# A change to a kernel

A Trainium2 kernel in raw Bass. Each change is traced through the code before it is run; then its result is given, and at the end why.

## The inputs

From the reference program:

~~~python
kernel_name = 'mk_prb_d1_jaxref_r8_b5fa3d'
~~~

The reference program's inputs, by name, type and shape:

~~~text
L0_attn_x: float32 [16, 256, 256]
L0_attn_gamma: float32 [256]
L0_attn_beta: float32 [256]
L0_attn_W1: float32 [128, 256]
L0_attn_b1: float32 [128]
L0_attn_W2: float32 [64, 128]
L0_attn_b2: float32 [64]
L0_attn_W3: float32 [1, 64]
L0_attn_b3: float32 [1]
L0_attn_Wqkv: float32 [192, 256]
L0_attn_bqkv: float32 [192]
L0_attn_Wout: float32 [256, 64]
L0_attn_bout: float32 [256]
L0_ffn_router: float32 [256, 8]
L0_ffn_w_up_gate: float32 [8, 256, 352]
L0_ffn_w_down: float32 [8, 176, 256]
L0_ffn_shared_w_up_gate: float32 [256, 1408]
L0_ffn_shared_w_down: float32 [704, 256]
~~~

## The kernel

This version passes the check below. Parts that the changes do not touch are left out, as marked.

~~~python
import concourse.bass as bass
from concourse import mybir
from contextlib import ExitStack
def lsn_attention_moe_block(
    nc: bass.Bass,
    x_d: bass.AP,
    gamma_d: bass.AP,
    beta_d: bass.AP,
    w1t_d: bass.AP,
    b1_d: bass.AP,
    w2t_d: bass.AP,
    b2_d: bass.AP,
# ... lines 13 to 24 left out
):
    f32 = mybir.dt.float32
    u32 = mybir.dt.uint32
    ALU = mybir.AluOpType
    ACT = mybir.ActivationFunctionType
    AX = mybir.AxisListType.X
    ds = bass.ds
    P = 128
    NB, S, D = x_d.shape
    DC = D // P
    NT = NB * S // P
    HALVES = S // P
    F1, G2 = w2t_d.shape
    KD = woutt_d.shape[0]
    HEADS, HD = 32, KD // 32
    TOPK = max(1, int(S * 0.1))
    ROUNDS = (TOPK + 7) // 8
    EPS = 1e-5
    SCALE = float(HD) ** -0.5
    E = router_d.shape[1]
    TOKENS = NB * S
    CAP = -(-TOKENS * 2 * 5 // (E * 4))
    SLOTS = E * CAP
# ... lines 48 to 52 left out
    UNIT = 4
    STEP_ROWS = 2 * UNIT
    STEPS = P // STEP_ROWS
# ... lines 56 to 66 left out
    slot_dram = nc.dram_tensor("slot_inputs", (SLOTS, D), f32, kind="Internal").ap()
    yslot_dram = nc.dram_tensor("slot_outputs", (SLOTS, D), f32, kind="Internal").ap()
    ctx = ExitStack()
    with ctx:
        def sb(name, shape, dt=f32):
            return ctx.enter_context(nc.sbuf_tensor(name, shape, dt))
        def sem(name):
            return ctx.enter_context(nc.semaphore(name))
        xn1 = sb("xn1", [P, NT, D])
        xT1 = sb("xT1", [P, DC, TOKENS])
        qao = sb("qao", [P, NT, KD])
# ... lines 78 to 88 left out
        bqkv = sb("bqkv", [P, 3 * KD])
        bout = sb("bout", [P, D])
        ident = sb("ident", [P, P])
        earlier = sb("earlier", [P, P])
        ones = sb("ones", [P, P])
        iota8 = sb("iota8", [P, E])
        batch_row = sb("batch_row", [P, NB])
# ... lines 96 to 102 stand in the diff
            at = taken[0]
            taken[0] = at + n
            assert taken[0] <= ARENA
            view = arena[:, at:at + n]
            if len(dims) == 1:
                return view.rearrange("p (a b) -> p a b", a=dims[0])
            if len(dims) == 2:
                return view.rearrange("p (a b c) -> p a b c", a=dims[0], b=dims[1])
# ... lines 111 to 126 stand in the diff
        gidx = sb("gidx", [P, 2, ROUNDS * 8], u32)
        smax = sb("smax", [P, HEADS])
# ... lines 129 to 135 stand in the diff
        xn2T = part(DC * S, DC)
        kvs = part(HALVES * 2 * KD, HALVES)
        stats = part(2 * HALVES * 6, 2, HALVES)
        mv = part(2 * HALVES * 2, 2, HALVES)
# ... lines 140 to 149 stand in the diff
        eden = part(NT)
        hot = [part(NT * E, NT) for _ in range(2)]
        hots = part(NT * E, NT)
        filled = part(NT * E, NT)
        base = part(NT * E, NT)
        hotpos = [part(NT * E, NT) for _ in range(2)]
        pos = part(NT * 2, NT)
        posc = part(NT * 2, NT)
# ... lines 158 to 164 stand in the diff
        wdn = [part(2 * D, 2) for _ in range(2)]
        xTe = [part(DC * 256, DC) for _ in range(2)]
        sge = [part(2 * 256, 2) for _ in range(2)]
        hTe = [part(2 * 256, 2) for _ in range(2)]
# ... lines 169 to 174 stand in the diff
        aoT = part(512)
        ys = part(CT * 2 * D, CT, 2)
# ... lines 177 to 190 stand in the diff
        def ps2_before(s):
            if s >= PS2:
                return s - PS2
            return max(x for x in range(BSTEPS) if x % PS2 == s) - BSTEPS
        def ps_sim(h):
            return ps[:, 6 + h, 0:S]
# ... lines 197 to 208 left out
        ln_step = sem("ln_step")
        rstd_ready = sem("rstd_ready")
        t1_ready = sem("t1_ready")
        t2_ready = sem("t2_ready")
        xT1s_ready = sem("xT1s_ready")
        xn2T_ready = sem("xn2T_ready")
        h_ready = sem("h_ready")
        h_saved = sem("h_saved")
# ... lines 217 to 223 stand in the diff
        hot_ready = sem("hot_ready")
        dlog_ready = sem("dlog_ready")
        exp_routed = sem("exp_routed")
        counts_ready = sem("counts_ready")
        route_done = sem("route_done")
        scattered = sem("scattered")
# ... lines 230 to 233 left out
        l3_done = sem("l3_done")
        sim_copied = sem("sim_copied")
        diag_cleared = sem("diag_cleared")
        topk_step = sem("topk_step")
# ... lines 238 to 240 left out
        attn_step = sem("attn_step")
# ... lines 242 to 262 left out
        resid_loaded = sem("resid_loaded")
        resid_ready = sem("resid_ready")
# ... lines 265 to 275 stand in the diff
        GROUPS = STEPS // 2
        def dve_rows(s):
            return 6 if s % STEPS < 4 else 5
        passed = {name: sem(f"{name}_passed") for name in ("dve", "pe", "pool")}
        def wait_alone(eng, name, what, value):
            eng.wait_ge(what, value)
            eng.sem_inc(passed[name], 1)
        block = ctx.enter_context(nc.Block())
        @block.sync
        def _(sp):
            sp.dma_start(xn1[:, 0:HALVES, :], x_t[:, 0:HALVES, :]).then_inc(x_first_loaded, 16)
            for s in started:
                sp.sem_inc(s, START)
# ... lines 289 to 302 left out
            ):
                sp.dma_start(dst, src).then_inc(consts_loaded, 16)
            sp.wait_ge(made, 1)
            sp.dma_start(w3win[0:G2, 32:33], w3_d.rearrange("o g -> g o")).then_inc(consts_loaded, 16)
            sp.dma_start(w3win[G2:2 * G2, 34:35], w3_d.rearrange("o g -> g o")).then_inc(consts_loaded, 16)
            rest = NT - HALVES
            for i in range(3):
                a, b = HALVES + rest * i // 3, HALVES + rest * (i + 1) // 3
                sp.dma_start(xn1[:, a:b, :], x_t[:, a:b, :]).then_inc(x_rest_loaded, 16)
            sp.wait_ge(made, 2)
            zv = slot_dram.rearrange("(k p n) d -> k p (n d)", k=5, p=P)
            for k in range(5):
                sp.dma_start(zv[k], zeros).then_inc(slots_zeroed, 16)
            with sp.Fori(0, NB) as b:
# ... lines 317 to 323 stand in the diff
                  .then_inc(xe_loaded[i], 16)
                sp.dma_start(wug[i], wug_d[ds(e, 1), :, :].rearrange("o (c p) m -> p (o c) m", p=P))\
                  .then_inc(we_loaded[i], 16)
                sp.dma_start(wdn[i][0:IM], wdn_d[ds(e, 1), :, :].rearrange("o (m p) d -> p (o m) d", p=IM))\
                  .then_inc(we_loaded[i], 16)
            def store_expert(e, i, last_group):
                sp.wait_ge(down_copied, START + last_group)
# ... lines 331 to 334 left out
            sp.dma_start(swug, swug_d.rearrange("(c p) m -> p c m", p=P)).then_inc(shared_loaded, 16)
            full = J // P
            sp.dma_start(swdn[:, 0:full, :], swdn_d[0:full * P, :].rearrange("(c p) d -> p c d", p=P))\
              .then_inc(shared_loaded, 16)
            sp.dma_start(swdn[0:J - full * P, full, :], swdn_d[full * P:J, :]).then_inc(shared_loaded, 16)
            with sp.Fori(0, E // 2 - 1) as j:
                for i in range(2):
                    sp.wait_ge(down_done, j * GB + GPE * (i + 1))
                    load_expert(j * 2 + (2 + i), i)
# ... lines 344 to 349 stand in the diff
            load_resid(0)
            with sp.Fori(0, NCH - 1) as c:
                load_resid(c + 1)
                sp.dma_start(out_t[:, ds(c * CT, CT), :], fin).then_inc(out_stored, 16)
            sp.wait_ge(comb_step, START + NCH * CS)
            sp.dma_start(out_t[:, (NCH - 1) * CT:NCH * CT, :], fin).then_inc(out_stored, 16)
            sp.wait_ge(out_stored, START + 16 * NCH)
        @block.gpsimd
        def _(pool):
            nc.gpsimd.memset(w3win[:, :], 0.0).then_inc(made, 1)
            nc.gpsimd.memset(zeros, 0.0).then_inc(made, 1)
            nc.gpsimd.memset(ident[:, :], 0.0).then_inc(made, 1)
            nc.gpsimd.memset(earlier[:, :], 1.0).then_inc(made, 1)
            nc.gpsimd.memset(ones[:, :], 1.0).then_inc(made, 1)
# ... lines 364 to 367 left out
            nc.gpsimd.affine_select(out=earlier[:, :], in_=earlier[:, :], compare_op=ALU.is_gt, fill=0.0, base=0,
                                    pattern=[[1, P]], channel_multiplier=-1).then_inc(made, 1)
            nc.gpsimd.iota(iota8[:, :], pattern=[[1, E]], base=0, channel_multiplier=0,
                           allow_small_or_imprecise_dtypes=True).then_inc(made, 1)
            nc.gpsimd.iota(batch_row[:, :], pattern=[[S, NB]], base=0, channel_multiplier=0,
# ... lines 373 to 393 stand in the diff
                                        pattern=[[-1, S]], channel_multiplier=1).then_inc(diag_cleared, 1)
                if not first:
                    wait_alone(pool, "pool", attn_step, (t - 1) * AS)
                for r in range(TOPK):
                    if r % 8 == 0:
                        wait_alone(pool, "pool", idx_ready, t * ROUNDS + (r // 8 + 1))
                    pool.indirect_dma_start(
# ... lines 401 to 415 stand in the diff
                pool.wait_ge(comb_step, START + c * CS)
                pool.wait_ge(aoT_done, START + c)
                nc.gpsimd.tensor_copy(aos, qao[:, ds(c * CT, CT), :]).then_inc(ao_fetched, 1)
                nc.gpsimd.tensor_copy(ysidx[:, :, :], slot_get[:, ds(c * CT, CT), :]).then_inc(ysidx_ready, 1)
                wait_alone(pool, "pool", ysidx_ready, c + 1)
                for n in range(CT):
                    for k in range(2):
                        pool.indirect_dma_start(
                            out=ys[:, n, k, :], out_offset=None, in_=yslot_dram,
                            in_offset=bass.IndirectOffsetOnAxis(ap=ysidx[:, n, k:k + 1], axis=0)).then_inc(ys_gathered, 16)
                pool.wait_ge(resid_loaded, c * 16 + 16)
                nc.gpsimd.tensor_tensor(resid, resid, xn1[:, ds(c * CT, CT), :], ALU.add).then_inc(resid_ready, 1)
                pool.wait_ge(resid_ready, c * 2 + 1)
                nc.gpsimd.tensor_tensor(resid, resid, bout[:, :].unsqueeze(1).to_broadcast([P, CT, D]), ALU.add)\
                    .then_inc(resid_ready, 1)
        @block.tensor
        def _(pe):
# ... lines 433 to 440 stand in the diff
                last.then_inc(t1_ready, 1)
                pe.wait_ge(ln_step, START + b * LN + LN)
                pe.wait_ge(xn2T_ready, START + b * DC)
                for h in range(HALVES):
                    for c in range(DC):
                        last = nc.tensor.transpose(ps_t2[:, c, h * P:(h + 1) * P], xn2s[:, h, c * P:(c + 1) * P], ident[:, :])
                last.then_inc(t2_ready, 1)
                pe.wait_ge(xT1s_ready, START + b + 1)
                pe.wait_ge(qkv_saved, START + b * 3)
# ... lines 450 to 453 left out
                pe.wait_ge(xn2T_ready, START + b * DC + DC)
                pe.wait_ge(h_saved, START + b * 2)
# ... lines 456 to 458 left out
                for h in range(HALVES):
                    for c in range(DC):
# ... lines 461 to 473 stand in the diff
                if not (first and s < PS2):
                    pe.wait_ge(r2_done, b * BSTEPS + (ps2_before(s) + 1))
# ... lines 476 to 480 left out
            def layer3(steps, s):
                pe.wait_ge(r2_done, steps)
                q, h = s % STEPS // 2, s // STEPS
                for a in range(2):
                    for c in range(4):
                        at = 32 - (UNIT * q + a)
                        last = nc.tensor.matmul(ps_sim(h)[32 * c:32 * c + 32, :], w3win[:, at:at + 32],
                                                r2[:, (s - 1 + c // 2) % R2, 512 * (c % 2) + a * S:512 * (c % 2) + (a + 1) * S],
                                                start=(q == 0 and a == 0), stop=(q == GROUPS - 1 and a == 1))
                last.then_inc(l3_done, 1)
# ... lines 491 to 496 stand in the diff
                        if s % STEPS == 3 and not first:
                            pe.wait_ge(sim_copied, b * HALVES + (s // STEPS - 1))
                        layer3(b * BSTEPS + (s - 1), s - 2)
            pair_batch(0, True)
            with pe.Fori(1, NB) as b:
# ... lines 502 to 548 left out
            pe.wait_ge(down_copied, START + GB * (E // 2))
# ... lines 550 to 574 left out
        def step_rows(s):
            return [32 * (2 * (s % 2) + k // UNIT) + UNIT * (s % STEPS // 2) + k % UNIT for k in range(STEP_ROWS)]
        @block.scalar
        def _(act):
            act.wait_ge(consts_loaded, CONSTS)
# ... lines 580 to 587 stand in the diff
                                         bias=beta[:, c:c + 1]).then_inc(xn2T_ready, 1)
# ... lines 589 to 601 stand in the diff
                    act.wait_ge(l2_done, b * BSTEPS + (s - R1 + 1))
                rows = step_rows(s)
                for k in range(dve_rows(s), STEP_ROWS):
                    at = b * S + ((s // STEPS) * P + rows[k])
                    last = nc.scalar.activation(r1[:, s % R1, k, :], hneg[:, ds(b * S, S)], ACT.Relu, bias=hb[:, ds(at, 1)])
                last.then_inc(r1_act, 1)
            def relu2(steps, s, wait_group):
                act.wait_ge(l2_done, steps)
                if wait_group is not None:
                    act.wait_ge(l3_done, wait_group)
                nc.scalar.activation(r2[:, s % R2, :].rearrange("p (u n) -> p u n", u=2), ps_l2(s), ACT.Relu, bias=b2[:, 0:1]).then_inc(r2_done, 1)
# ... lines 613 to 619 stand in the diff
                nc.scalar.activation(sc, sc, ACT.Exp, scale=SCALE).then_inc(exp_ready, 1)
            def pair_batch(b, first):
# ... lines 622 to 627 stand in the diff
                        relu2(b * BSTEPS + s, (s - 1) % BSTEPS, None if first and s - 1 < R2 else b * (BSTEPS // 2) + ((s - 1) // 2 - 1))
                    if s % STEPS == 10 and not first:
                        exp_scores(b * HALVES + (h - 2))
            pair_batch(0, True)
            with act.Fori(1, NB) as b:
# ... lines 633 to 648 stand in the diff
                        copy_xt(j, g + 1)
                    act.wait_ge(gu_done, j * GB + (g + 1))
# ... lines 651 to 656 stand in the diff
                    act.wait_ge(sgu_done, c * JC + (m + 1))
                    if m >= 2:
                        act.wait_ge(smul_done, c * JC + (m - 1))
                    nc.scalar.activation(sgs[m % 2][0:w], ps[0:w, 2 * (m % 2), :], ACT.Silu).then_inc(ssilu_done, 1)
                act.wait_ge(aoT_done, START + c + 1)
                act.wait_ge(sdown_done, START + c * CT)
# ... lines 663 to 759 stand in the diff
                    dve.wait_ge(l2_done, b * BSTEPS + (s - R1 + 1))
            def relu1_rows(b, s, ks):
                rows = step_rows(s)
                for k in ks:
                    at = b * S + ((s // STEPS) * P + rows[k])
# ... lines 765 to 771 stand in the diff
                else:
                    wait_alone(dve, "dve", topk_step, t * TS + 3 * r)
                nc.vector.max(top8[:, r, :], zs[r]).then_inc(topk_step, 1)
            def topk_find(t, r):
                wait_alone(dve, "dve", topk_step, t * TS + (3 * r + 1))
                if r < ROUNDS - 1:
                    nc.vector.match_replace(zs[r + 1], top8[:, r, :], zs[r], LOWEST).then_inc(topk_step, 1)
                nc.vector.max_index(idx8[:, r, :], top8[:, r, :], zs[r]).then_inc(topk_step, 1)
            def topk_rows(t, h, b, r):
                dve.wait_ge(topk_step, t * TS + min(3 * r + 3, TS))
                nc.vector.tensor_scalar(gidx[:, h, 8 * r:8 * r + 8], idx8[:, r, :], batch_row[:, ds(b, 1)], None, ALU.add)\
                    .then_inc(idx_ready, 1)
            def attention(t, h, a):
                n = t * AS
                if a == 0:
                    dve.wait_ge(prod_ready, t + 1)
                    nc.vector.tensor_tensor(sc.rearrange("p r h -> p (r h)"),
                                            prod.rearrange("p r (h d) -> p (r h) d", d=2)[:, :, 0],
                                            prod.rearrange("p r (h d) -> p (r h) d", d=2)[:, :, 1], ALU.add).then_inc(attn_step, 1)
                elif a == 1:
                    dve.wait_ge(attn_step, n + 1)
                    nc.vector.tensor_reduce(smax[:, :], sc.rearrange("p r h -> p h r"), AX, ALU.max).then_inc(attn_step, 1)
                elif a == 2:
                    dve.wait_ge(attn_step, n + 2)
                    nc.vector.tensor_tensor(sc, sc, smax[:, :].unsqueeze(1).to_broadcast([P, TOPK, HEADS]), ALU.subtract)\
                        .then_inc(attn_step, 1)
                elif a == 3:
                    dve.wait_ge(exp_ready, t + 1)
                    nc.vector.tensor_reduce(sden[:, :], sc.rearrange("p r h -> p h r"), AX, ALU.add).then_inc(attn_step, 1)
                elif a == 4:
                    dve.wait_ge(attn_step, n + 4)
                    nc.vector.reciprocal(srec[:, :], sden[:, :]).then_inc(attn_step, 1)
                elif a == 5:
                    nc.vector.tensor_tensor(pv.rearrange("p r (h d) -> p r h d", d=2),
                                            kvg[:, h, :, KD:2 * KD].rearrange("p r (h d) -> p r h d", d=2),
                                            sc.unsqueeze(3).to_broadcast([P, TOPK, HEADS, 2]), ALU.mult).then_inc(attn_step, 1)
                elif a == 6:
                    dve.wait_ge(attn_step, n + 6)
                    nc.vector.tensor_reduce(aosum[:, :], pv.rearrange("p r k -> p k r"), AX, ALU.add).then_inc(attn_step, 1)
                elif a == 7:
                    dve.wait_ge(attn_step, n + 7)
                    nc.vector.tensor_tensor(qao[:, ds(t, 1), :].rearrange("p o (h d) -> p (o h) d", d=2),
                                            aosum[:, :].rearrange("p (h d) -> p h d", d=2),
                                            srec[:, :].unsqueeze(2).to_broadcast([P, HEADS, 2]), ALU.mult).then_inc(attn_step, 1)
            AT = {7: (0,), 8: (1,), 9: (2,), 13: (3,), 14: (4, 5), 15: (6, 7)}
            TOP = 6
            def pair_batch(b, first):
                for s in range(BSTEPS):
                    h, s16 = s // STEPS, s % STEPS
                    r = s16 - TOP
# ... lines 822 to 827 stand in the diff
                        topk_max(prev, r)
                    if topk and r:
                        topk_rows(prev, 1 - h, prev_b, r - 1)
                    for a in () if first else AT.get(s16, ()):
                        attention(b * HALVES + (h - 2), h, a)
# ... lines 833 to 836 left out
            with dve.Fori(1, NB) as b:
                pair_batch(b, False)
            for r in range(ROUNDS):
# ... lines 840 to 848 stand in the diff
                if g >= 2:
                    dve.wait_ge(down_done, j * GB + (g - 1))
                nc.vector.tensor_tensor(hTe[g % 2][0:IM], sge[g % 2][0:IM], ps_up(g), ALU.mult).then_inc(mul_done, 1)
            def copy_down(j, g):
                i = g // GPE
                dve.wait_ge(down_done, j * GB + (g + 1))
                if g % GPE == 0:
# ... lines 856 to 867 stand in the diff
                    w = min(P, J - m * P)
                    dve.wait_ge(ssilu_done, c * JC + (m + 1))
                    nc.vector.tensor_tensor(hTs[0:w, m, :], sgs[m % 2][0:w], ps[0:w, 2 * (m % 2) + 1, :], ALU.mult)\
# ... lines 871 to 878 left out
                for n in range(CT):
                    dve.wait_ge(comb_step, START + c * CS + (n + 1))
                    nc.vector.scalar_tensor_tensor(fin[:, n, :], ys[:, n, 1, :], route_w[:, ds(c * CT + n, 1), 1:2].rearrange("p a b -> p (a b)"),
                                                   fin[:, n, :], ALU.mult, ALU.add).then_inc(comb_step, 1)
                dve.wait_ge(resid_ready, c * 2 + 2)
                for n in range(CT):
                    dve.wait_ge(comb_step, START + c * CS + (CT + n + 1))
                    nc.vector.tensor_tensor(fin[:, n, :], fin[:, n, :], resid[:, n, :], ALU.add).then_inc(comb_step, 1)
# ... lines 887 to 912 left out
~~~

## The check

Each version is built for the chip and then run in the instruction-level simulator with its race detector on. The run must end, and the outputs must be finite and agree with the reference within bounds. A version can fail by a data race, a semaphore race, a deadlock, NaN or inf, wrong values, a read of memory that it has not written, or a refusal by the build. The simulator fills memory that was never written with NaN and refuses most reads of bytes that still belong to an earlier tile.

## Change 1, to the kernel above

~~~diff
--- before.py
+++ after.py
@@ -96,7 +96,7 @@
         route_w = sb("route_w", [P, NT, 2])
         slot_get = sb("slot_get", [P, NT, 2], u32)
         slot_put = sb("slot_put", [P, NT * 2], u32)
-        ARENA = 31700
+        ARENA = 31392
         arena = sb("arena", [P, ARENA])
         taken = [0]
         def part(n, *dims):
@@ -111,16 +111,16 @@
             return view
         hneg = part(TOKENS)
         hb = part(TOKENS)
-        pair_base = taken[0]
+        rows_base = taken[0]
         r1 = part(R1 * STEP_ROWS * S, R1, STEP_ROWS)
         r2 = part(R2 * 2 * 512, R2)
+        attn_base = taken[0]
         kvg = part(2 * TOPK * 2 * KD, 2, TOPK)
         prod = part(TOPK * KD, TOPK)
         sc = part(TOPK * HEADS, TOPK)
         pv = part(TOPK * KD, TOPK)
         z0 = part(S)
         z1 = part(S)
-        z2 = part(S)
         pair_end = taken[0]
         top8 = sb("top8", [P, ROUNDS, 8])
         idx8 = sb("idx8", [P, ROUNDS, 8], u32)
@@ -129,7 +129,7 @@
         sden = sb("sden", [P, HEADS])
         srec = sb("srec", [P, HEADS])
         aosum = sb("aosum", [P, KD])
-        taken[0] = pair_base
+        taken[0] = rows_base
         xn1s = part(HALVES * D, HALVES)
         xn2s = part(HALVES * D, HALVES)
         xT1s = part(DC * S, DC)
@@ -140,10 +140,12 @@
         veps = part(2 * HALVES, 2)
         rstd = part(2 * HALVES, 2)
         neg_half = part(HALVES)
+        zeros = part(SLOTS // P * D // 5)
+        assert taken[0] <= attn_base
+        taken[0] = attn_base + TOPK * 2 * KD
         logits = part(NT * E, NT)
-        zeros = part(SLOTS // P * D // 5)
         best = part(NT * E, NT)
-        besti = sb("besti", [P, NT, E], u32)
+        besti = part(NT * E, NT).bitcast(u32)
         expert = part(NT * 2, NT)
         dlog = part(NT)
         edlog = part(NT)
@@ -158,7 +160,7 @@
         slotf = part(NT * 2, NT)
         over = part(NT * 2, NT)
         valid = part(NT * 2, NT)
-        assert taken[0] <= pair_end
+        assert taken[0] <= attn_base + 2 * TOPK * 2 * KD
         taken[0] = 0
         xe = [part(NPE * D, NPE) for _ in range(2)]
         wug = [part(DC * 2 * I, DC) for _ in range(2)]
@@ -169,6 +171,8 @@
         oute = [part(NPE * D, NPE) for _ in range(2)]
         swug = part(DC * 2 * J, DC)
         swdn = part(JC * D, JC)
+        assert taken[0] <= attn_base
+        taken[0] = attn_base
         sgs = [part(512) for _ in range(2)]
         hTs = part(JC * 512, JC)
         aos = part(CT * KD, CT)
@@ -177,14 +181,16 @@
         resid = part(CT * D, CT)
         fin = part(CT * D, CT)
         ysidx = sb("ysidx", [P, CT, 2], u32)
+        xstage = sb("xstage", [P, HALVES, D])
+        istage = sb("istage", [P, HALVES * 2], u32)
         ps = ctx.enter_context(nc.psum_tensor("ps", [P, 8, 512], f32))
         ps_t1 = ps[:, 0, :].rearrange("p (c s) -> p c s", c=DC)
         ps_t2 = ps[:, 1, :].rearrange("p (c s) -> p c s", c=DC)
         ps_h = ps[:, 2, 0:S]
         ps_qkv = ps[:, 3, :].rearrange("p (h n) -> p h n", h=HALVES)
         ps_logit = ps[:, 4, 0:HALVES * E].rearrange("p (h n) -> p h n", h=HALVES)
-        ps_before = ps[:, 5, 0:NT * E].rearrange("p (t e) -> p t e", e=E)
-        ps_count = ps[:, 6, 0:NT * E].rearrange("p (t e) -> p t e", e=E)
+        ps_before = ps[:, 7, 0:NT * E].rearrange("p (t e) -> p t e", e=E)
+        ps_count = ps[:, 7, NT * E:2 * NT * E].rearrange("p (t e) -> p t e", e=E)
         PS2 = 3
         def ps_l2(s):
             return ps[:, 2 * (s % PS2):2 * (s % PS2) + 2, :]
@@ -217,7 +223,7 @@
         qkv_ready = sem("qkv_ready")
         qkv_saved = sem("qkv_saved")
         kv_stored = sem("kv_stored")
-        xn1_kept = sem("xn1_kept")
+        staged = sem("staged")
         xT1_kept = sem("xT1_kept")
         slots_zeroed = sem("slots_zeroed")
         route_step = sem("route_step")
@@ -265,11 +271,12 @@
         comb_step = sem("comb_step")
         out_stored = sem("out_stored")
         START = 1
-        started = [ln_step, t1_ready, t2_ready, xT1s_ready, xn2T_ready, h_saved, qkv_ready, qkv_saved, kv_stored, xn1_kept,
+        started = [ln_step, t1_ready, t2_ready, xT1s_ready, xn2T_ready, h_saved, qkv_ready, qkv_saved, kv_stored,
                    xT1_kept, down_copied, y_stored[0], y_stored[1], comb_step, aoT_done, aoT_copied, sdown_done, out_stored]
         N_CONST = 13 + 2 * DC
         CONSTS = 16 * N_CONST
-        LN = 2 * (3 * HALVES + 1)
+        LN1 = 4 * HALVES + 1
+        LN = LN1 + 3 * HALVES + 1
         TS = 3 * ROUNDS - 1
         AS = 8
         CS = 3 * CT
@@ -317,7 +324,16 @@
                 sp.wait_ge(qkv_saved, START + b * 3 + 3)
                 sp.dma_start(kv_dram[ds(b * S, S), :].rearrange("(h p) n -> p h n", p=P), kvs)\
                   .then_inc(kv_stored, 16)
-            sp.wait_ge(attn_step, AS * NT)
+            sp.wait_ge(route_done, 1)
+            sp.wait_ge(ln_step, START + NB * LN)
+            def stage(b):
+                sp.dma_start(xstage[:, :, :], xn1[:, ds(b * HALVES, HALVES), :]).then_inc(staged, 16)
+                sp.dma_start(istage[:, :], slot_put[:, ds(b * (HALVES * 2), HALVES * 2)]).then_inc(staged, 16)
+            stage(0)
+            with sp.Fori(1, NB) as b:
+                sp.wait_ge(scattered, b * (16 * 2 * HALVES))
+                stage(b)
+            sp.wait_ge(l3_done, NT * GROUPS)
             sp.wait_ge(scattered, 16 * 2 * NT)
             def load_expert(e, i):
                 sp.dma_start(xe[i], slot_dram[ds(e * CAP, CAP), :].rearrange("(p n) d -> p n d", p=P))\
@@ -344,6 +360,7 @@
                     store_expert(j * 2 + i, i, j * GB + GPE * (i + 1))
             for i in range(2):
                 store_expert(E - 2 + i, i, GB * (E // 2 - 1) + GPE * (i + 1))
+            sp.wait_ge(attn_step, AS * NT)
             def load_resid(c):
                 sp.wait_ge(comb_step, START + c * CS)
                 sp.dma_start(resid, x_t[:, ds(c * CT, CT), :]).then_inc(resid_loaded, 16)
@@ -373,21 +390,17 @@
                            allow_small_or_imprecise_dtypes=True).then_inc(made, 1)
             with pool.Fori(0, NB) as b:
                 for r in range(2):
-                    pool.wait_ge(ln_step, START + b * LN + (r * (LN // 2) + 2 * HALVES + 1))
+                    pool.wait_ge(ln_step, START + b * LN + (r * LN1 + 2 * HALVES + 1))
                     nc.gpsimd.tensor_tensor(rstd[:, r, :], veps[:, r, :], neg_half, ALU.pow).then_inc(rstd_ready, 1)
-                pool.wait_ge(ln_step, START + b * LN + LN // 2)
-                nc.gpsimd.tensor_copy(xn1[:, ds(b * HALVES, HALVES), :], xn1s).then_inc(xn1_kept, 1)
-                pool.wait_ge(xT1s_ready, START + b + 1)
-                nc.gpsimd.tensor_copy(xT1[:, :, ds(b * S, S)], xT1s).then_inc(xT1_kept, 1)
-            pool.wait_ge(xn1_kept, START + NB)
+            pool.wait_ge(kv_stored, START + 16 * NB)
             pool.wait_ge(slots_zeroed, 16 * 5)
-            pool.wait_ge(route_done, 1)
-            for t in range(NT):
+            def scatter_tile(b, h):
+                if h == 0:
+                    wait_alone(pool, "pool", staged, b * 32 + 32)
                 for k in range(2):
                     pool.indirect_dma_start(
-                        out=slot_dram, out_offset=bass.IndirectOffsetOnAxis(ap=slot_put[:, 2 * t + k:2 * t + k + 1], axis=0),
-                        in_=xn1[:, t, :], in_offset=None, bounds_check=SLOTS - 1, oob_is_err=False).then_inc(scattered, 16)
-            pool.wait_ge(kv_stored, START + 16 * NB)
+                        out=slot_dram, out_offset=bass.IndirectOffsetOnAxis(ap=istage[:, 2 * h + k:2 * h + k + 1], axis=0),
+                        in_=xstage[:, h, :], in_offset=None, bounds_check=SLOTS - 1, oob_is_err=False).then_inc(scattered, 16)
             def gather_tile(t, h, first):
                 wait_alone(pool, "pool", sim_copied, t + 1)
                 nc.gpsimd.affine_select(out=z0, in_=z0, compare_op=ALU.not_equal, fill=0.0, base=P * h,
@@ -401,15 +414,20 @@
                         out=kvg[:, h, r, :], out_offset=None, in_=kv_dram,
                         in_offset=bass.IndirectOffsetOnAxis(ap=gidx[:, h, r:r + 1], axis=0)).then_inc(gathered, 16)
                 pool.wait_ge(gathered, (t + 1) * (16 * TOPK))
-                pool.wait_ge(attn_step, (t - 1) * AS + 1) if not first else None
+                if not (first and h == 0):
+                    pool.wait_ge(attn_step, (t - 1) * AS + 1)
                 nc.gpsimd.tensor_tensor(prod, kvg[:, h, :, 0:KD],
                                         qao[:, ds(t, 1), :].to_broadcast([P, TOPK, KD]), ALU.mult)\
                     .then_inc(prod_ready, 1)
             gather_tile(0, 0, True)
-            gather_tile(1, 1, False)
+            scatter_tile(0, 0)
+            gather_tile(1, 1, True)
+            scatter_tile(0, 1)
             with pool.Fori(1, NB) as b:
-                gather_tile(b * HALVES, 0, False)
-                gather_tile(b * HALVES + 1, 1, False)
+                for h in range(HALVES):
+                    gather_tile(b * HALVES + h, h, False)
+                    scatter_tile(b, h)
+            pool.wait_ge(attn_step, AS * NT)
             pool.wait_ge(y_stored[0], START + 16 * (E // 2))
             pool.wait_ge(y_stored[1], START + 16 * (E // 2))
             with pool.Fori(0, NCH) as c:
@@ -433,8 +451,8 @@
             pe.wait_ge(consts_loaded, CONSTS)
             pe.wait_ge(made, 10)
             with pe.Fori(0, NB) as b:
-                pe.wait_ge(ln_step, START + b * LN + LN // 2)
-                pe.wait_ge(xT1s_ready, START + b)
+                pe.wait_ge(ln_step, START + b * LN + (LN1 - HALVES))
+                pe.wait_ge(xT1_kept, START + b)
                 for h in range(HALVES):
                     for c in range(DC):
                         last = nc.tensor.transpose(ps_t1[:, c, h * P:(h + 1) * P], xn1s[:, h, c * P:(c + 1) * P], ident[:, :])
@@ -461,13 +479,13 @@
                         last = nc.tensor.matmul(ps_qkv[:, h, 0:3 * KD], xn2T[:, c, h * P:(h + 1) * P], wqkvt[:, c, :],
                                                 start=(c == 0), stop=(c == DC - 1))
                 last.then_inc(qkv_ready, 1)
-            pe.wait_ge(hot_ready, 1)
             pe.wait_ge(h_saved, START + 2 * NB)
-            hv = hots.rearrange("p t e -> p (t e)")
-            nc.tensor.matmul(ps_before.rearrange("p t e -> p (t e)"), earlier[:, :], hv, start=True, stop=True)
-            nc.tensor.matmul(ps_count.rearrange("p t e -> p (t e)"), ones[:, :], hv, start=True, stop=True)\
-                .then_inc(counts_ready, 1)
-            pe.wait_ge(route_done, 1)
+            pe.wait_ge(qkv_saved, START + 3 * NB)
+            def count_choices():
+                pe.wait_ge(hot_ready, 1)
+                hv = hots.rearrange("p t e -> p (t e)")
+                nc.tensor.matmul(ps[:, 7, 0:NT * E], earlier[:, :], hv, start=True, stop=True)
+                nc.tensor.matmul(ps[:, 7, NT * E:2 * NT * E], ones[:, :], hv, start=True, stop=True).then_inc(counts_ready, 1)
             def layer2(b, s, first):
                 pe.wait_ge(r1_dve, b * BSTEPS + (s + 1))
                 pe.wait_ge(r1_act, b * BSTEPS + (s + 1))
@@ -491,6 +509,10 @@
             def pair_batch(b, first):
                 for s in range(BSTEPS):
                     layer2(b, s, first)
+                    if first and s == 8:
+                        count_choices()
+                    if first and s == STEPS:
+                        pe.wait_ge(route_done, 1)
                     if s == 1 and not first:
                         layer3(b * BSTEPS, BSTEPS - 1)
                     elif s % 2 == 1 and s > 1:
@@ -580,8 +602,8 @@
             with act.Fori(0, NB) as b:
                 act.wait_ge(t1_ready, START + b + 1)
                 act.wait_ge(qkv_ready, START + b)
-                act.wait_ge(xT1_kept, START + b)
                 nc.scalar.activation(xT1s, ps_t1, ACT.Copy).then_inc(xT1s_ready, 1)
+                nc.scalar.activation(xT1[:, :, ds(b * S, S)], ps_t1, ACT.Copy).then_inc(xT1_kept, 1)
                 act.wait_ge(t2_ready, START + b + 1)
                 for c in range(DC):
                     nc.scalar.activation(xn2T[:, c, :], ps_t2[:, c, :], ACT.Identity, scale=gamma[:, c:c + 1],
@@ -589,13 +611,9 @@
                 act.wait_ge(h_ready, b + 1)
                 nc.scalar.activation(hneg[:, ds(b * S, S)], ps_h, ACT.Copy, scale=-1.0).then_inc(h_saved, 1)
                 nc.scalar.activation(hb[:, ds(b * S, S)], ps_h, ACT.Identity, bias=b1[:, 0:1]).then_inc(h_saved, 1)
-            act.wait_ge(dlog_ready, 1)
-            nc.scalar.activation(edlog, dlog, ACT.Exp).then_inc(exp_routed, 1)
-            act.wait_ge(route_done, 1)
             act.wait_ge(slots_zeroed, 16 * 5)
             act.wait_ge(kv_stored, START + 16 * NB)
             act.wait_ge(h_saved, START + 2 * NB)
-            act.wait_ge(xn1_kept, START + NB)
             act.wait_ge(xT1_kept, START + NB)
             def relu1(b, s, first):
                 if not (first and s < R1):
@@ -613,7 +631,7 @@
             def copy_sim(t, h, first):
                 act.wait_ge(l3_done, t * GROUPS + GROUPS)
                 if not first:
-                    act.wait_ge(topk_step, t * TS + (3 - TS))
+                    act.wait_ge(topk_step, t * TS)
                 nc.scalar.activation(z0, ps_sim(h), ACT.Identity, bias=b3[:, 0:1]).then_inc(sim_copied, 1)
             def exp_scores(t):
                 act.wait_ge(attn_step, t * AS + 3)
@@ -622,6 +640,9 @@
                 for s in range(BSTEPS):
                     h = s // STEPS
                     relu1(b, s, first)
+                    if first and s == 8:
+                        act.wait_ge(dlog_ready, 1)
+                        nc.scalar.activation(edlog, dlog, ACT.Exp).then_inc(exp_routed, 1)
                     if s % STEPS == 3 and not (first and h == 0):
                         copy_sim(b * HALVES + (h - 1), 1 - h, first)
                     if not (first and s == 0):
@@ -633,16 +654,13 @@
                 pair_batch(b, False)
             relu2(NB * BSTEPS, BSTEPS - 1, NB * (BSTEPS // 2) - 2)
             copy_sim(NT - 1, 1, False)
-            exp_scores(NT - 2)
-            exp_scores(NT - 1)
-            act.wait_ge(attn_step, AS * NT)
             act.wait_ge(l3_done, NT * GROUPS)
             def copy_xt(j, g):
                 act.wait_ge(xt_done, j * GB + (g + 1))
                 if g >= 2:
                     act.wait_ge(gu_done, j * GB + (g - 1))
                 nc.scalar.activation(xTe[g % 2], ps_xt(g), ACT.Copy).then_inc(xt_copied, 1)
-            with act.Fori(0, E // 2) as j:
+            def expert_pair(j, attended=None):
                 copy_xt(j, 0)
                 for g in range(GB):
                     if g < GB - 1:
@@ -651,6 +669,13 @@
                     if g >= 2:
                         act.wait_ge(mul_done, j * GB + (g - 1))
                     nc.scalar.activation(sge[g % 2][0:IM], ps_gate(g), ACT.Silu).then_inc(silu_done, 1)
+                    if g == 5 and attended is not None:
+                        exp_scores(attended)
+            for j in range(2):
+                expert_pair(j, NT - 2 + j)
+            with act.Fori(2, E // 2) as j:
+                expert_pair(j)
+            act.wait_ge(attn_step, AS * NT)
             with act.Fori(0, NCH) as c:
                 for m in range(JC):
                     w = min(P, J - m * P)
@@ -663,97 +688,105 @@
                 nc.scalar.activation(aoT[0:KD], ps[0:KD, 4, :], ACT.Copy).then_inc(aoT_copied, 1)
         @block.vector
         def _(dve):
-            def layernorms(b, chunk):
-                n = [0]
-                def done(ins):
-                    n[0] += 1
-                    ins.then_inc(ln_step, 1)
-                for r in range(2):
+            def layernorm(b, r):
+                at = START + b * LN + r * LN1
+                def source(h):
+                    return xn1[:, ds(b * HALVES + h, 1), :].rearrange("p o d -> p (o d)") if r == 0 else xn1s[:, h, :]
+                dve.wait_ge(ln_step, at)
+                for h in range(HALVES):
+                    nc.vector.bn_stats(stats[:, r, h, :], source(h)).then_inc(ln_step, 1)
+                for h in range(HALVES):
+                    wait_alone(dve, "dve", ln_step, at + (HALVES + h))
+                    nc.vector.bn_aggr(mv[:, r, h, :], stats[:, r, h, :]).then_inc(ln_step, 1)
+                dve.wait_ge(ln_step, at + 2 * HALVES)
+                nc.vector.tensor_scalar(veps[:, r, :], mv[:, r, :, 1], EPS, None, ALU.add).then_inc(ln_step, 1)
+            def normalize(b, r):
+                dve.wait_ge(rstd_ready, b * 2 + (r + 1))
+                dve.wait_ge(t2_ready if r else t1_ready, START + b)
+                for h in range(HALVES):
+                    x_h = xn1[:, ds(b * HALVES + h, 1), :].rearrange("p o d -> p (o d)")
+                    nc.vector.tensor_scalar((xn2s if r else xn1s)[:, h, :], xn1s[:, h, :] if r else x_h, mv[:, r, h, 0:1],
+                                            rstd[:, r, h:h + 1], ALU.subtract, ALU.mult).then_inc(ln_step, 1)
+                if r == 0:
                     for h in range(HALVES):
-                        dve.wait_ge(ln_step, START + b * LN + (n[0] if r == 0 else n[0] - 1))
-                        src = xn1[:, ds(b * HALVES + h, 1), :] if r == 0 else xn1s[:, h:h + 1, :]
-                        done(nc.vector.bn_stats(stats[:, r, h, :], src.rearrange("p o d -> p (o d)")))
-                    for h in range(HALVES):
-                        wait_alone(dve, "dve", ln_step, START + b * LN + (n[0] - 1))
-                        done(nc.vector.bn_aggr(mv[:, r, h, :], stats[:, r, h, :]))
-                    dve.wait_ge(ln_step, START + b * LN + n[0])
-                    done(nc.vector.tensor_scalar(veps[:, r, :], mv[:, r, :, 1], EPS, None, ALU.add))
-                    dve.wait_ge(rstd_ready, b * 2 + (r + 1))
-                    if r == 0:
-                        dve.wait_ge(t1_ready, START + b)
-                        dve.wait_ge(xn1_kept, START + b)
-                    else:
-                        dve.wait_ge(t2_ready, START + b)
-                    for h in range(HALVES):
-                        src = xn1[:, ds(b * HALVES + h, 1), :] if r == 0 else xn1s[:, h:h + 1, :]
-                        dst = (xn1s if r == 0 else xn2s)[:, h, :]
-                        done(nc.vector.tensor_scalar(dst, src.rearrange("p o d -> p (o d)"), mv[:, r, h, 0:1],
-                                                     rstd[:, r, h:h + 1], ALU.subtract, ALU.mult))
-            def save_projections(b):
+                        x_h = xn1[:, ds(b * HALVES + h, 1), :].rearrange("p o d -> p (o d)")
+                        nc.vector.tensor_scalar(x_h, x_h, mv[:, r, h, 0:1], rstd[:, r, h:h + 1], ALU.subtract, ALU.mult)\
+                            .then_inc(ln_step, 1)
+            def save_queries(b):
+                dve.wait_ge(qkv_ready, START + b + 1)
+                nc.vector.tensor_tensor(qao[:, ds(b * HALVES, HALVES), :], ps_qkv[:, :, 0:KD],
+                                        bqkv[:, 0:KD].unsqueeze(1).to_broadcast([P, HALVES, KD]), ALU.add).then_inc(qkv_saved, 1)
+                nc.vector.tensor_copy(logits[:, ds(b * HALVES, HALVES), :], ps_logit).then_inc(qkv_saved, 1)
+            def save_keys(b):
                 dve.wait_ge(qkv_ready, START + b + 1)
                 dve.wait_ge(kv_stored, START + b * 16)
-                nc.vector.tensor_tensor(qao[:, ds(b * HALVES, HALVES), :], ps_qkv[:, :, 0:KD],
-                                        bqkv[:, 0:KD].unsqueeze(1).to_broadcast([P, HALVES, KD]), ALU.add).then_inc(qkv_saved, 1)
                 nc.vector.tensor_tensor(kvs, ps_qkv[:, :, KD:3 * KD],
                                         bqkv[:, KD:3 * KD].unsqueeze(1).to_broadcast([P, HALVES, 2 * KD]), ALU.add)\
                     .then_inc(qkv_saved, 1)
-                nc.vector.tensor_copy(logits[:, ds(b * HALVES, HALVES), :], ps_logit).then_inc(qkv_saved, 1)
             dve.wait_ge(x_first_loaded, 16)
-            layernorms(0, 0)
+            for r in range(2):
+                layernorm(0, r)
+                normalize(0, r)
             dve.wait_ge(x_rest_loaded, 48)
             dve.wait_ge(consts_loaded, CONSTS)
             with dve.Fori(1, NB) as b:
-                layernorms(b, 1)
-                save_projections(b - 1)
-            save_projections(NB - 1)
+                layernorm(b, 0)
+                save_queries(b - 1)
+                normalize(b, 0)
+                layernorm(b, 1)
+                save_keys(b - 1)
+                normalize(b, 1)
+            save_queries(NB - 1)
+            save_keys(NB - 1)
             steps = [0]
             def link(ins):
                 steps[0] += 1
                 ins.then_inc(route_step, 1)
                 dve.wait_ge(route_step, steps[0])
+            def route_choose():
+                for t in range(NT):
+                    nc.vector.max(best[:, t, :], logits[:, t, :]).then_inc(route_step, 1)
+                steps[0] = NT
+                dve.wait_ge(route_step, NT)
+                link(nc.vector.tensor_tensor(dlog.rearrange("p (t o) -> p t o", o=1), best[:, :, 1:2], best[:, :, 0:1], ALU.subtract))
+                dve.sem_inc(dlog_ready, 1)
+                for t in range(NT):
+                    nc.vector.max_index(besti[:, t, :], best[:, t, :], logits[:, t, :]).then_inc(route_step, 1)
+                steps[0] += NT
+                dve.wait_ge(route_step, steps[0])
+                link(nc.vector.tensor_copy(expert, besti[:, :, 0:2]))
+                for k in range(2):
+                    link(nc.vector.tensor_tensor(hot[k], iota8[:, :].unsqueeze(1).to_broadcast([P, NT, E]),
+                                                 expert[:, :, k:k + 1].to_broadcast([P, NT, E]), ALU.is_equal))
+                nc.vector.tensor_tensor(hots, hot[0], hot[1], ALU.add).then_inc(hot_ready, 1)
+            def route_place():
+                dve.wait_ge(exp_routed, 1)
+                link(nc.vector.tensor_scalar(eden, edlog, 1.0, None, ALU.add))
+                w0 = route_w[:, :, 0:1].rearrange("p t o -> p (t o)")
+                w1 = route_w[:, :, 1:2].rearrange("p t o -> p (t o)")
+                link(nc.vector.reciprocal(w0, eden))
+                link(nc.vector.tensor_tensor(w1, w0, edlog, ALU.mult))
+                dve.wait_ge(counts_ready, 1)
+                for e in range(E):
+                    link(nc.vector.tensor_tensor_scan(filled[:, :, e], ones[:, 0:NT], ps_count[:, :, e], 0.0, ALU.mult, ALU.add))
+                link(nc.vector.tensor_tensor(base, filled, ps_count, ALU.subtract))
+                link(nc.vector.tensor_tensor(base, base, ps_before, ALU.add))
+                for k in range(2):
+                    link(nc.vector.tensor_tensor(hotpos[k], hot[k], base, ALU.mult))
+                    link(nc.vector.tensor_reduce(pos[:, :, k], hotpos[k], AX, ALU.add))
+                link(nc.vector.tensor_scalar(posc, pos, float(CAP - 1), None, ALU.min))
+                link(nc.vector.tensor_scalar(valid, pos, float(CAP), None, ALU.is_lt))
+                link(nc.vector.tensor_scalar(over, pos, float(CAP), float(2 * SLOTS), ALU.is_ge, ALU.mult))
+                link(nc.vector.scalar_tensor_tensor(slotf, expert, float(CAP), posc, ALU.mult, ALU.add))
+                link(nc.vector.tensor_copy(slot_get[:, :, :], slotf))
+                link(nc.vector.tensor_tensor(slot_put[:, :].rearrange("p (t k) -> p t k", k=2), slotf, over, ALU.add))
+                link(nc.vector.tensor_tensor(route_w[:, :, :], route_w[:, :, :], valid, ALU.mult))
+                dve.sem_inc(route_done, 1)
             dve.wait_ge(made, 10)
             dve.wait_ge(qkv_saved, START + 3 * NB)
-            for t in range(NT):
-                nc.vector.max(best[:, t, :], logits[:, t, :]).then_inc(route_step, 1)
-            steps[0] = NT
-            dve.wait_ge(route_step, NT)
-            link(nc.vector.tensor_tensor(dlog.rearrange("p (t o) -> p t o", o=1), best[:, :, 1:2], best[:, :, 0:1], ALU.subtract))
-            dve.sem_inc(dlog_ready, 1)
-            for t in range(NT):
-                nc.vector.max_index(besti[:, t, :], best[:, t, :], logits[:, t, :]).then_inc(route_step, 1)
-            steps[0] += NT
-            dve.wait_ge(route_step, steps[0])
-            link(nc.vector.tensor_copy(expert, besti[:, :, 0:2]))
-            for k in range(2):
-                link(nc.vector.tensor_tensor(hot[k], iota8[:, :].unsqueeze(1).to_broadcast([P, NT, E]),
-                                             expert[:, :, k:k + 1].to_broadcast([P, NT, E]), ALU.is_equal))
-            nc.vector.tensor_tensor(hots, hot[0], hot[1], ALU.add).then_inc(hot_ready, 1)
-            dve.wait_ge(exp_routed, 1)
-            link(nc.vector.tensor_scalar(eden, edlog, 1.0, None, ALU.add))
-            w0 = route_w[:, :, 0:1].rearrange("p t o -> p (t o)")
-            w1 = route_w[:, :, 1:2].rearrange("p t o -> p (t o)")
-            link(nc.vector.reciprocal(w0, eden))
-            link(nc.vector.tensor_tensor(w1, w0, edlog, ALU.mult))
-            dve.wait_ge(counts_ready, 1)
-            for e in range(E):
-                link(nc.vector.tensor_tensor_scan(filled[:, :, e], ones[:, 0:NT], ps_count[:, :, e], 0.0, ALU.mult, ALU.add))
-            link(nc.vector.tensor_tensor(base, filled, ps_count, ALU.subtract))
-            link(nc.vector.tensor_tensor(base, base, ps_before, ALU.add))
-            for k in range(2):
-                link(nc.vector.tensor_tensor(hotpos[k], hot[k], base, ALU.mult))
-                link(nc.vector.tensor_reduce(pos[:, :, k], hotpos[k], AX, ALU.add))
-            link(nc.vector.tensor_scalar(posc, pos, float(CAP - 1), None, ALU.min))
-            link(nc.vector.tensor_scalar(valid, pos, float(CAP), None, ALU.is_lt))
-            link(nc.vector.tensor_scalar(over, pos, float(CAP), float(2 * SLOTS), ALU.is_ge, ALU.mult))
-            link(nc.vector.scalar_tensor_tensor(slotf, expert, float(CAP), posc, ALU.mult, ALU.add))
-            link(nc.vector.tensor_copy(slot_get[:, :, :], slotf))
-            link(nc.vector.tensor_tensor(slot_put[:, :].rearrange("p (t k) -> p t k", k=2), slotf, over, ALU.add))
-            link(nc.vector.tensor_tensor(route_w[:, :, :], route_w[:, :, :], valid, ALU.mult))
-            dve.sem_inc(route_done, 1)
             dve.wait_ge(slots_zeroed, 16 * 5)
             dve.wait_ge(kv_stored, START + 16 * NB)
             dve.wait_ge(h_saved, START + 2 * NB)
-            dve.wait_ge(xn1_kept, START + NB)
             dve.wait_ge(xT1_kept, START + NB)
             def relu1_begin(b, s, first):
                 if not (first and s < R1):
@@ -765,7 +798,7 @@
                     row = nc.vector.tensor_scalar(r1[:, s % R1, k, :], hneg[:, ds(b * S, S)], hb[:, ds(at, 1)], 0.0, ALU.add, ALU.max)
                     if k == dve_rows(s) - 1:
                         row.then_inc(r1_dve, 1)
-            zs = [z0, z1, z2, z1]
+            zs = [z0, z1, z0, z1]
             def topk_max(t, r):
                 if r == 0:
                     wait_alone(dve, "dve", diag_cleared, t + 1)
@@ -822,6 +855,10 @@
                     topk = 0 <= r <= ROUNDS and not (first and h == 0)
                     prev, prev_b = b * HALVES + (h - 1), b if h else b - 1
                     n = dve_rows(s)
+                    if first and s == 4:
+                        route_choose()
+                    if first and s == 10:
+                        route_place()
                     relu1_begin(b, s, first)
                     relu1_rows(b, s, range(2))
                     if topk and r < ROUNDS:
@@ -840,9 +877,6 @@
                 topk_max(NT - 1, r)
                 topk_find(NT - 1, r)
                 topk_rows(NT - 1, 1, NB - 1, r)
-            for t in (NT - 2, NT - 1):
-                for a in range(AS):
-                    attention(t, t % 2, a)
             dve.wait_ge(l3_done, NT * GROUPS)
             def gate_times_up(j, g):
                 dve.wait_ge(silu_done, j * GB + (g + 1))
@@ -856,12 +890,19 @@
                     dve.wait_ge(y_stored[i], START + j * 16)
                 n0 = 2 * (g % GPE)
                 nc.vector.tensor_copy(oute[i][:, n0:n0 + 2, :], ps_down(g)).then_inc(down_copied, 1)
-            with dve.Fori(0, E // 2) as j:
+            EAT = {2: (0,), 3: (1,), 4: (2,), 6: (3, 4), 7: (5,), 8: (6,), 9: (7,)}
+            def expert_pair(j, attended=None):
                 for g in range(GB):
                     gate_times_up(j, g)
                     if g:
                         copy_down(j, g - 1)
+                    for a in () if attended is None else EAT.get(g, ()):
+                        attention(attended, attended % 2, a)
                 copy_down(j, GB - 1)
+            for j in range(2):
+                expert_pair(j, NT - 2 + j)
+            with dve.Fori(2, E // 2) as j:
+                expert_pair(j)
             with dve.Fori(0, NCH) as c:
                 dve.wait_ge(sdown_done, START + c * CT)
                 for m in range(JC):
~~~

### Trace

1. The hunks, in diff order.
   - `ARENA` 31700 to 31392. `pair_base` becomes `rows_base`, `attn_base` is new, and `z2` goes.
   - Prologue scratch sits under `attn_base`. Route scratch sits in the second half of `kvg`, with `besti` bitcast there. Shared-expert buffers start at `attn_base`. `xstage` and `istage` are new.
   - `ps_before` and `ps_count` both move to bank 7.
   - `xn1_kept` goes and `staged` comes. `LN1` and `LN` change.
   - SP: staging copies, expert loads after `l3_done` and `scattered`, and the `attn_step` wait moved after the expert stores.
   - Pool: copies removed, `scatter_tile` interleaved with `gather_tile`, new `prod` guard, late `attn_step` wait.
   - PE: `xT1_kept` guard, `count_choices` at s=8, `route_done` wait at s=16.
   - ACT: second copy into `xT1`, `edlog` at s=8, `copy_sim` waits for `t * TS`, `exp_scores` of the last two tiles inside expert pairs.
   - DVE: layernorm split, routing at s=4 and s=10, `zs = [z0, z1, z0, z1]`, last two attentions inside expert pairs by `EAT`.

2. Layernorm counts. HALVES is 2 (the old `LN` with `HALVES = S // P`, two sim banks `6 + h`). Pass r=0 makes 2 stats, 2 aggr, 1 veps, 2 into `xn1s` and 2 in place, so 9 = `LN1`. Pass r=1 makes 7, so `LN` = 16. Pool waits for +5 and +14, which are the two veps writes. PE waits for `LN1 - HALVES` = +7, where `xn1s` is complete. The numbers agree.

3. Is `xn1s` overwritten early? `normalize(b, 0)` waits `t1_ready` START+b, and `layernorm(b, 0)` waited for all of batch b-1. The in-place write of `x_h` follows a read of the same row on the same engine. VectorE is strict FIFO and the next operation does not start before the pipe empties, so the earlier reads are over. The next reader, SP's `stage`, waits `ln_step, START + NB * LN`.

4. `ps_t1` is read twice by ACT. PE's next transposes wait `xT1_kept, START + b`, incremented by the second read, and that also covers the first. `xT1s` has only PE readers now, covered by `qkv_ready, START + b`.

5. Queries and keys. `save_keys(b-1)` keeps `kv_stored, START + b * 16` for its own index. Three increments of `qkv_saved` per batch remain, and SP waits for all three before storing `kvs`. `save_queries(b-1)` needs PE's batch b-1, whose inputs were normalised one trip earlier, so no cycle forms.

6. Bank 7 for the counts. `ps_sim(1)` is also bank 7. Its first `layer3` has argument s-2=17 at s=19, and PE waits `route_done` at s=16. The second `start=True` matmul clears only bits; its columns differ from the first's, and nothing accumulates afterwards. The Trainium skill's page on PSUM says that the bits, not the data, are cleared. DVE reads after `counts_ready`. One PSUM input each: `filled, ps_count` and `base, ps_before`.

7. Can routing block batch 0? DVE runs `route_choose` at s=4 without outside waits. ACT waits `dlog_ready` at s=8, raised at s=4. PE waits `hot_ready` after `layer2(8)`, which needs rows of steps 0 to 8, all before DVE's s=10. `route_place` then finds both counts coming. This part runs through.

8. Route scratch against `kvg`. `gather_tile(0, 0, True)` writes only `kvg[:, 0]`. The second half is first written by `gather_tile(1, 1, True)`, after `scatter_tile(0, 0)` waited `staged` >= 32, and SP stages only after `route_done`. Those lines order the overlap.

9. Staging. `stage(b)` waits `scattered` >= 64b, the complete total of earlier batches (four DMAs of 16 each). `scatter_tile(b, 0)` waits 32b+32, both copies complete. No partial count can satisfy either wait.

10. Top-k with `z0` reused. `match_replace` of r=1 writes `z0` after `topk_step` t*TS+4, beyond `max_index` of r=0 (the third increment). `copy_sim` for tile t waits t*TS, all of the previous tile. No reader of `z0` is left.

11. Now the end of the attention. In the last batch `AT` gives DVE tiles NT-4 and NT-3, so `attn_step` reaches (NT-2)*AS. The removed loop `for t in (NT - 2, NT - 1)` had supplied the rest before the experts. Now `attention(NT-2, ..., 0)` is issued in `expert_pair(0, NT - 2)` at g=2, behind `gate_times_up(0, 0)`, `(0, 1)` and `(0, 2)`. The first of these waits `silu_done` >= 1.

12. Who needs that increment earlier? Pool, last trip b=NB-1, h=1, is `gather_tile(NT - 1, 1, False)`. Its first `attn_step` wait is for `(t - 1) * AS` = (NT-2)*AS, which is met. After the gathers comes `pool.wait_ge(attn_step, (t - 1) * AS + 1)` = (NT-2)*AS + 1, exactly the increment by attention step 0 of tile NT-2. `scatter_tile(NB - 1, 1)` stands after this on Pool's queue.

13. Who needs that scatter? Two DMAs per tile give `scattered` 32 each. With the last tile missing, it stops at 32*(NT-1). SP waits `sp.wait_ge(scattered, 16 * 2 * NT)` before `load_expert` is even defined, so before every expert load.

14. Can `silu_done` rise without a load? ACT's `copy_xt(0, 0)` waits `xt_done`, and `Silu` waits `gu_done`, both from PE. PE's expert lines are left out, but `load_expert` is where `xe` and `xe_loaded` come from, and expert inputs cannot be transposed before them in a program that passed. PE therefore stays idle.

15. The cycle is: DVE attention step 0 of NT-2 needs `silu_done`. That needs the expert 0 load, which needs the last scatter on Pool. The scatter needs `attn_step` (NT-2)*AS+1, which needs the same DVE instruction. Does an escape exist in the tail after `pair_batch`? Printed DVE lines there run top-k for NT-1 and wait `l3_done`, with no attention. `exp_scores(NT-2)` moved into ACT's pair too, at g=5. No escape is printed.

16. Remaining places. `sgs`, `aos`, `resid` and the rest lie over `kvg`, `prod`, `sc` and the start of `pv`; ACT, Pool and SP each wait `attn_step, AS * NT` first. PE's expert banks against the last `copy_sim` depend on left-out lines. SBUF shrinks: arena -1232 bytes and `besti` gone, `xstage` and `istage` added at comparable size.

17. Weighing: the cycle in step 15 holds on every schedule and involves only counts, whereas the PSUM question of step 16 would arise only once the experts start. The forecast is a hang at the end of the last batch, with Pool, SP, ACT, PE and DVE all waiting.

Verdict before the run: it deadlocks (chance of passing: 4 in 100).

### Result

The version deadlocked.

~~~text
DeadlockException: Deadlock detected!
simulate(): machine quiescent with 27 timeline(s) still parked — deadlock:
  core 0 I-149: parked on SemWait { wait: SyncWait { sync_type: semaphore, id: 124, ant_name: Some("scattered"), wait_mode: sem_ge_imm, wait_value: Some(1024), wait_reg: None }, receive_overhead_ns: 0 }
  core 0 I-1730: parked on SemWait { wait: SyncWait { sync_type: semaphore, id: 138, ant_name: Some("xe_loaded0"), wait_mode: sem_ge_reg, wait_value: None, wait_reg: Some("PE_tmp_1727") }, receive_overhead_ns: 29 }
  core 0 I-3226: parked on SemWait { wait: SyncWait { sync_type: semaphore, id: 142, ant_name: Some("xt_done"), wait_mode: sem_ge_imm, wait_value: Some(1), wait_reg: None }, receive_overhead_ns: 8 }
[cut]
~~~

## Trying a fix

Steps 12 to 15 found this cycle: SP's `I-149` waits for `scattered` 1024 = 16*2*32, PE for `xe_loaded0`, ACT for `xt_done` 1. The rest is cut. With the moved attention and Pool's `prod` guard kept, a repair must issue the last scatter before that guard, yet after its gathers, so expert loads still follow `copy_sim` of the last tile.

~~~diff
--- before.py
+++ after.py
@@ -402,5 +402,6 @@
                         out=slot_dram, out_offset=bass.IndirectOffsetOnAxis(ap=istage[:, 2 * h + k:2 * h + k + 1], axis=0),
                         in_=xstage[:, h, :], in_offset=None, bounds_check=SLOTS - 1, oob_is_err=False).then_inc(scattered, 16)
-            def gather_tile(t, h, first):
+            def gather_tile(b, h, first):
+                t = b * HALVES + h
                 wait_alone(pool, "pool", sim_copied, t + 1)
                 nc.gpsimd.affine_select(out=z0, in_=z0, compare_op=ALU.not_equal, fill=0.0, base=P * h,
@@ -415,4 +416,5 @@
                         in_offset=bass.IndirectOffsetOnAxis(ap=gidx[:, h, r:r + 1], axis=0)).then_inc(gathered, 16)
                 pool.wait_ge(gathered, (t + 1) * (16 * TOPK))
+                scatter_tile(b, h)
                 if not (first and h == 0):
                     pool.wait_ge(attn_step, (t - 1) * AS + 1)
@@ -421,11 +423,8 @@
                     .then_inc(prod_ready, 1)
             gather_tile(0, 0, True)
-            scatter_tile(0, 0)
-            gather_tile(1, 1, True)
-            scatter_tile(0, 1)
+            gather_tile(0, 1, True)
             with pool.Fori(1, NB) as b:
                 for h in range(HALVES):
-                    gather_tile(b * HALVES + h, h, False)
-                    scatter_tile(b, h)
+                    gather_tile(b, h, False)
             pool.wait_ge(attn_step, AS * NT)
             pool.wait_ge(y_stored[0], START + 16 * (E // 2))
~~~

The last scatter now needs only the first `attn_step` count (NT-2)*AS and its gathers, so `scattered` reaches 1024 and DVE reaches attention step 0 of tile NT-2. `staged` and `scattered` counts stay the same, and `scatter_tile(0, 0)` still precedes the first write to the second half of `kvg`. Tile 0's `prod` now follows staging, which waits on nothing from it. The main risk is a fault first reached in the expert phase, whose PE lines are left out. Chance of passing: 83 in 100.

The patched version passed the check.

The run confirms that the cycle is gone; the patched version was not run on a chip. The patch cures the fault and keeps the moved attention, but each tile's product now stands behind its scatters, and for `h == 0` behind the `staged` wait too. That the scatter "must" come "after its gathers" is too strict: a scatter between `wait_alone(pool, "pool", sim_copied, t + 1)` and the gathers would also keep the expert loads behind the last `copy_sim`. That the loads have to follow that copy rests on PE's left-out bank lines, so it is not shown here. "Needs only" holds for the `attn_step` counts alone: the last scatter also stands behind the `sim_copied`, `idx_ready` and `staged` waits, none of which depends on attention step 0 of tile NT-2.

## Why change 1 failed

The deciding rule comes from the code: a queue runs in order, and no increment may sit behind a wait that depends on it. Before the change, every scatter was issued ahead of the first `gather_tile`, and the loop `for t in (NT - 2, NT - 1)` ran before the experts. A chip would hang as well: the Trainium skill's page on debugging hangs lists unsatisfiable waits as a cause.

The trace in hindsight. The verdict was right, and by the real cause. Steps 11 to 15 decided it, and the pass of the patched version agrees.

Step 3 is false in "the next operation does not start before the pipe empties". The Trainium skill's page on the Vector engine says that a next op that is not held starts earlier. The verdict does not rest on it.

Step 14 rested on left-out PE lines; the parked waits bear it out. Step 15's missing escape is borne out by the DVE lines between the last `pair_batch` and the experts, which are all printed.

Step 16 left PE's expert banks against the last `copy_sim` open. The failing run stopped too early to test that. The patched version ran the experts with the race detector on and passed. There Pool's last scatter stands behind `wait_alone(pool, "pool", sim_copied, t + 1)`, which orders the expert loads after that copy; that PE touches those banks only after a load is likely, as its lines are left out.

To carry over. When work is moved from before a phase into that phase, list every wait on its increments and see what stands behind each wait on the same queue. If the moved work, in its new place, can be reached only after any of that, directly or through other queues, the waits close a cycle. Here DVE reaches the moved attention only after an expert load, and the load needs the last scatter.
